# A change to a kernel

A Trainium2 kernel in raw Bass. Each change is traced through the code before it is run; then its result is given, and at the end why.

## The inputs

From the reference program:

~~~python
kernel_name = 'mk_gnn_ffn_d2_gnn_r8_4e0767'
~~~

The reference program's inputs, by name, type and shape:

~~~text
x: float32 [1250, 512]
src: int32 [20000]
dst: int32 [20000]
edge_attr_4: float32 [20000, 4]
edge_attr_8: float32 [20000, 8]
edge_weight: float32 [20000]
L0_gnn_weight: float32 [512, 512]
L0_gnn_bias: float32 [512]
L0_ffn_ln1_g: float32 [512]
L0_ffn_ln1_b: float32 [512]
L0_ffn_wq: float32 [512, 512]
L0_ffn_wk: float32 [512, 512]
L0_ffn_wv: float32 [512, 512]
L0_ffn_wo: float32 [512, 512]
L0_ffn_ln2_g: float32 [512]
L0_ffn_ln2_b: float32 [512]
L0_ffn_wr: float32 [512, 64]
L0_ffn_w1: float32 [64, 512, 256]
L0_ffn_b1: float32 [64, 256]
L0_ffn_w2: float32 [64, 256, 512]
L0_ffn_b2: float32 [64, 512]
L1_gnn_W_up0: float32 [128, 128]
L1_gnn_W_up1: float32 [128, 128]
L1_gnn_W_mlp1: float32 [8, 64]
L1_gnn_W_mlp2: float32 [64, 64]
L1_gnn_W_mlp3: float32 [64, 64]
L1_gnn_W_mlp4: float32 [64, 512]
L1_gnn_W_out0: float32 [256, 128]
L1_gnn_W_out1: float32 [256, 128]
L1_ffn_router_w1: float32 [128, 512]
L1_ffn_router_b1: float32 [128]
L1_ffn_router_w2: float32 [8, 128]
L1_ffn_router_b2: float32 [8]
L1_ffn_norm_s_w: float32 [512]
L1_ffn_norm_s_b: float32 [512]
L1_ffn_norm_t_w: float32 [512]
L1_ffn_norm_t_b: float32 [512]
L1_ffn_sp_in_w: float32 [4, 1536, 512]
L1_ffn_sp_in_b: float32 [4, 1536]
L1_ffn_sp_out_w: float32 [4, 512, 512]
L1_ffn_sp_out_b: float32 [4, 512]
L1_ffn_tq_w: float32 [4, 512, 512]
L1_ffn_tq_b: float32 [4, 512]
L1_ffn_tk_w: float32 [4, 512, 512]
L1_ffn_tk_b: float32 [4, 512]
L1_ffn_tv_w: float32 [4, 512, 512]
L1_ffn_tv_b: float32 [4, 512]
L1_ffn_tp_w: float32 [4, 512, 512]
L1_ffn_tp_b: float32 [4, 512]
L1_ffn_cross_in_w: float32 [1536, 512]
L1_ffn_cross_in_b: float32 [1536]
L1_ffn_cross_out_w: float32 [512, 512]
L1_ffn_cross_out_b: float32 [512]
L1_ffn_norm_mlp_w: float32 [512]
L1_ffn_norm_mlp_b: float32 [512]
L1_ffn_mlp_w1: float32 [2048, 512]
L1_ffn_mlp_b1: float32 [2048]
L1_ffn_mlp_w2: float32 [512, 2048]
L1_ffn_mlp_b2: float32 [512]
~~~

## The kernel

This version passes the check below. Parts that the changes do not touch are left out, as marked.

~~~python
from contextlib import ExitStack, contextmanager
import numpy as np
import concourse.bass as bass
from concourse import mybir
F32 = mybir.dt.float32
BF16 = mybir.dt.bfloat16
I32 = mybir.dt.int32
U32 = mybir.dt.uint32
ALU = mybir.AluOpType
ACT = mybir.ActivationFunctionType
AX = mybir.AxisListType.X
N = 1250
D = 512
TN = 125
NT = N // TN
DC = D // 128
E = 20000
EC = E // TN
# ... lines 19 to 34 left out
EXPERTS = 64
# ... lines 36 to 53 left out
def stage(nc, *names, carried=()):
    sems = [nc.alloc_semaphore(f"{n}_{nc.next_id()}") for n in names]
    with nc.Block() as block:
        yield (block, *sems)
    nc.clear_and_free_semaphores(sems + list(carried))
    nc.all_engine_barrier()
class Chain:
    def __init__(self, eng, sem):
        self.eng, self.sem, self.n = eng, sem, 0
    def mark(self, ins):
        self.n += 1
        ins.then_inc(self.sem, 1)
# ... lines 66 to 68 left out
    def join(self):
        self.eng.wait_ge(self.sem, self.n)
# ... lines 71 to 75 left out
def make_constants(nc, c):
    with stage(nc, "made", "loaded") as (block, made, loaded):
        @block.sync
        def _(sp):
            sp.dma_start(c.pcol[:, :], c.pcol_d).then_inc(loaded, 16)
            sp.wait_ge(loaded, 16)
        @block.gpsimd
        def _(pool):
            own = Chain(pool, made)
            pool.memset(c.ident[:, :], 0.0).then_inc(made, 1)
            pool.memset(c.lower[:, :], 1.0).then_inc(made, 1)
            pool.memset(c.ones[:, :], 1.0).then_inc(made, 1)
# ... lines 88 to 92 left out
            own.join()
            own.mark(pool.affine_select(out=c.ident[:, :], in_=c.ident[:, :], compare_op=ALU.not_equal,
                                        fill=1.0, base=0, pattern=[[-1, 128]], channel_multiplier=1))
            own.mark(pool.affine_select(out=c.lower[:, :], in_=c.lower[:, :], compare_op=ALU.is_gt,
                                        fill=0.0, base=0, pattern=[[1, 128]], channel_multiplier=-1))
            own.mark(pool.affine_select(out=c.causal[:, :], in_=c.causal[:, :], compare_op=ALU.is_ge,
                                        fill=-3.0e38, base=0, pattern=[[-1, 2 * TN]], channel_multiplier=1))
# ... lines 100 to 106 stand in the diff
        double = keep is not None
        stats = c.stats if counted else sb("ln_stats", [TN, NT, 6])
        mv = sb("ln_mv", [TN, NT, 2])
        root, second = (sb(f"ln_{n}", [TN, NT]) for n in ("root", "second"))
        first, shift = (keep[:, 0, :], keep[:, 1, :]) if double else (sb("ln_first", [TN, NT])[:, :], None)
        ps = ctx.enter_context(nc.psum_tensor(f"ln_ps_{nc.next_id()}", [128, 8, 512], F32))
        BANKS = 6
        groups = [range(0, 4), range(4, 8), range(8, NT)]
        turns = [(g, k) for g in range(len(groups)) for k in range(DC)]
        on_dve = lambda n: len(targets) > 1 or turns[n][1] < (3 if double else 2)
        on_act = lambda n: len(targets) > 1 or not on_dve(n)
        dve_by = lambda n: sum(1 for m in range(n) if on_dve(m))
        act_by = lambda n: sum(1 for m in range(n) if on_act(m))
        if router:
            w1_d, w2_d, b2_d, picked = router
            w1, w2, b2 = sb("ro_w1", [128, DC, 128]), sb("ro_w2", [128, 8]), sb("ro_b2", [1, 8])
            pooled, hid = sb("ro_pool", [128, DC]), sb("ro_h", [128, 1])
            row = sb("ro_row", [1, 4, 8])
            top, pad, idx = sb("ro_top", [1, 2, 8]), sb("ro_pad", [1, 2, 8]), sb("ro_idx", [1, 2, 8], U32)
# ... lines 126 to 134 stand in the diff
                if router:
                    sp.dma_start(w1[:, :, :], w1_d).then_inc(router_in, 16)
                    sp.dma_start(w2[:, :], w2_d).then_inc(router_in, 16)
                    sp.dma_start(b2[:, :], b2_d).then_inc(router_in, 16)
                if x_out is not None:
                    for to, of in in_two(tiles_of(x_out), x[:, :, :]):
                        sp.dma_start(to, of).then_inc(stored, 16)
                    n += 32
                if next_in is not None:
                    next_in(sp, ahead_in)
                if last_out is not None:
                    sp.wait_ge(normed, NT)
                    for to, of in in_two(tiles_of(last_out), z[:, :, :]):
                        sp.dma_start(to, of).then_inc(z_at[1], 16)
                if n:
                    sp.wait_ge(stored, n)
            def copied(eng, n, act):
# ... lines 152 to 156 left out
                if act:
                    eng.activation(d[:, k, lo:hi], src, ACT.Identity, bias=shift_by[:, k:k + 1], scale=gain[:, k:k + 1])\
                        .then_inc(act_copied, 1)
                else:
                    if len(targets) > 1:
                        eng.wait_ge(act_copied, act_by(n + 1))
                    eng.tensor_scalar(d[:, k, lo:hi], src, gain[:, k:k + 1], shift_by[:, k:k + 1], ALU.mult, ALU.add)\
                        .then_inc(dve_copied, 1)
            @block.vector
            def _(dve):
# ... lines 167 to 190 left out
                if router:
                    own.mark(dve.tensor_reduce(shifts[:, :], shift, AX, ALU.add))
                    dve.tensor_scalar(weight[:, :], first, c.mean_col[0:TN, :], None, ALU.mult).then_inc(weighed, 1)
                    own.join()
                    own.mark(dve.tensor_scalar(spread[:, :], c.iota[0:TN, 0:128], 0.0, shifts[:, :], ALU.mult, ALU.add))
                for i in range(NT):
                    dve.tensor_scalar(z[:, i, :], x[:, i, :], mv[:, i, 0:1], rate[:, i:i + 1], ALU.subtract, ALU.mult)\
                        .then_inc(normed, 1)
# ... lines 199 to 204 stand in the diff
                    dve.tensor_copy(mean[:, :], ps[0:1, BANKS, :]).then_inc(mean_out, 1)
                    dve.wait_ge(pool_turned, 1)
                    dve.tensor_copy(pooled[:, :], ps[:, BANKS + 1, 8:8 + DC]).then_inc(pool_ready, 1)
                    dve.wait_ge(l_sum, 1)
                    dve.wait_ge(router_in, 48)
                    own.step(dve.tensor_tensor(row[:, 2, :], ps[0:1, BANKS + 1, 128:136], b2[:, :], ALU.add))
                    own.step(dve.tensor_reduce(row[:, 3, 0:1], row[:, 2, :], AX, ALU.max))
                    dve.tensor_scalar(row[:, 0, :], row[:, 2, :], row[:, 3, 0:1], None, ALU.subtract).then_inc(shifted, 1)
                    dve.wait_ge(exps, 1)
# ... lines 214 to 217 left out
                    own.join()
# ... lines 219 to 223 left out
                    own.join()
                    own.step(dve.tensor_copy(picked[:, :], idx[:, :, 0]))
            @block.scalar
            def _(act):
                for k in range(2 if double else 1):
                    act.wait_ge(var, k + 1)
                    act.activation(root[:, :], root[:, :], ACT.Sqrt).then_inc(rooted, 1)
                for n in range(len(turns)):
                    if on_act(n):
                        copied(act, n, True)
                if router:
                    act.wait_ge(h_sum, 1)
                    act.activation(hid[:, :], ps[:, BANKS + 1, 0:1], ACT.Gelu, bias=c.pcol[:, PCOL["rt_b1"]]).then_inc(h_ready, 1)
                    act.wait_ge(shifted, 1)
# ... lines 238 to 244 stand in the diff
                    pe.wait_ge(normed, groups[g][-1] + 1)
                    for m, i in enumerate(groups[g]):
                        ins = pe.transpose(ps[:, n % BANKS, TN * m:TN * m + TN], z[:, i, 128 * k:128 * k + 128],
                                           c.ident[0:TN, 0:TN])
                    ins.then_inc(turned, 1)
                    if router and n < NT:
                        if n == 0:
                            pe.wait_ge(weighed, 1)
# ... lines 253 to 258 stand in the diff
                        pe.matmul(ps[:, BANKS + 1, 8 + k:9 + k], mean[:, 128 * k:128 * k + 128], c.ident[0:1, 0:1],
                                  start=True, stop=False)
                        ins = pe.matmul(ps[:, BANKS + 1, 8 + k:9 + k], spread[:, :], c.mean_col[0:TN, :], start=False, stop=True)
                    ins.then_inc(pool_turned, 1)
                    pe.wait_ge(pool_ready, 1)
                    pe.wait_ge(router_in, 48)
                    for k in range(DC):
                        ins = pe.matmul(ps[:, BANKS + 1, 0:1], w1[:, k, :], pooled[:, k:k + 1], start=(k == 0), stop=(k == DC - 1))
                    ins.then_inc(h_sum, 1)
                    pe.wait_ge(h_ready, 1)
                    pe.matmul(ps[0:1, BANKS + 1, 128:136], hid[:, :], w2[:, :], start=True, stop=True).then_inc(l_sum, 1)
def mlp(nc, c, src_t, w1_d, w2_d, b1, b2_d, res, part_d, out_d):
    F32R = mybir.dt.float32r
    groups = [range(0, 6), range(6, NT)]
# ... lines 273 to 277 left out
    with ExitStack() as ctx:
        sb = lambda name, shape, dt=F32: ctx.enter_context(nc.sbuf_tensor(f"{name}_{nc.next_id()}", shape, dt))
# ... lines 280 to 286 left out
        part = sb("ml_part", [TN, NT, D])
        b2 = sb("ml_b2", [TN, D])
        ph = ctx.enter_context(nc.psum_tensor(f"ml_ph_{nc.next_id()}", [128, 2, 512], F32))
        py = ctx.enter_context(nc.psum_tensor(f"ml_py_{nc.next_id()}", [128, 6, 512], F32))
        with stage(nc, "w_in0", "w_in1", "parts_in", "with_part", "with_bias", "s_high", "s_low", "w_high", "w_low",
# ... lines 292 to 318 left out
            def _(pool):
                pool.wait_ge(h_made, 1)
                pool.dma_start(b2[:, :], b2_d.to_broadcast((TN, D))).then_inc(parts_in, 16)
                for to, of in in_two(part[:, :, :], tiles_of(part_d)):
                    pool.dma_start(to, of).then_inc(parts_in, 16)
                pool.wait_ge(parts_in, 48)
                for i in range(NT):
                    pool.wait_ge(h_made, i + 3)
                    pool.tensor_tensor(res[:, i, :], res[:, i, :], part[:, i, :], ALU.add).then_inc(with_part, 1)
                    pool.wait_ge(with_part, i + 1)
                    pool.tensor_tensor(res[:, i, :], res[:, i, :], b2[:, :], ALU.add).then_inc(with_bias, 1)
                    pool.wait_ge(with_bias, i + 1)
            @block.tensor
            def _(pe):
                for n in range(len(CH) + 1):
                    if n < len(CH):
# ... lines 335 to 351 left out
                        ins.then_inc(h_sum, 1)
                    if n >= 1:
# ... lines 354 to 357 left out
                        if o == 0 and g == 1:
                            pe.wait_ge(finished, len(groups[0]))
# ... lines 360 to 366 left out
            def _(act):
# ... lines 368 to 377 left out
                for n, (g, o) in enumerate(CH):
                    if n + 1 < len(CH):
                        split(n + 1)
                    act.wait_ge(h_sum, n + 1)
# ... lines 382 to 421 left out
def attention(nc, c, q_src, kv_src, out_t, wq_d, wk_d, wv_d, bq_d, bk_d, scratch, causal=False, pick=None, send=None,
# ... lines 423 to 428 left out
    with ExitStack() as ctx:
        new = lambda at: (lambda name, shape, dt=F32: at.enter_context(nc.sbuf_tensor(f"{name}_{nc.next_id()}", shape, dt)))
        sb = new(ctx)
# ... lines 432 to 436 left out
        sb = new(main)
# ... lines 438 to 442 left out
        lower = sb("at_lower", [64, 2, 2 * TN])
# ... lines 444 to 496 left out
        score = [flat[:, 0:N], flat[:, 5 * 512 - N:5 * 512]]
# ... lines 498 to 512 left out
        act_by = lambda g: sum(1 for u, n in taken[:g] if by_act(u, n))
        dve_by = lambda g: g - act_by(g)
# ... lines 515 to 521 left out
        with stage(nc, "bias_in", "bias_set", "s_high", "s_low", "w_in0", "w_in1", "w_high", "w_low", "summed", "high",
# ... lines 523 to 531 left out
            def _(sp):
# ... lines 533 to 544 left out
                for x, (ci, kind, j, n) in enumerate(items):
# ... lines 546 to 553 left out
                    dst = q_d if kind == "q" else k_d
# ... lines 555 to 590 left out
            def _(pool):
# ... lines 592 to 603 left out
                def scale(x):
# ... lines 605 to 608 left out
                    dst = out_t[:, j, lo:hi].rearrange("q (i p) -> q i p", p=TN)
# ... lines 610 to 803 left out
            def _(dve):
# ... lines 805 to 884 left out
                for s in range(NU + 5):
# ... lines 886 to 899 left out
                    if sum_at(s) >= 0:
# ... lines 901 to 903 left out
                        dst = out_t[64 * h:64 * h + 64, j, TN * i:TN * i + 2 * TN]
# ... lines 905 to 913 left out
                dst = out_t[:, j, lo:hi].rearrange("q (i p) -> q i p", p=TN)
# ... lines 915 to 949 left out
def out_tokens(nc, c, o_t, w, y, before_d, keep, bias_d=None):
    F32R = mybir.dt.float32r
    with ExitStack() as ctx:
        sb = lambda name, shape, dt=F32: ctx.enter_context(nc.sbuf_tensor(f"{name}_{nc.next_id()}", shape, dt))
# ... lines 954 to 958 left out
        ps = ctx.enter_context(nc.psum_tensor(f"ot_ps_{nc.next_id()}", [128, 8, 512], F32))
# ... lines 960 to 964 left out
            def _(sp):
                if bias is not None:
                    sp.dma_start(bias[:, :], bias_d.to_broadcast((TN, D))).then_inc(bias_in, 16)
                for to, of in in_two(res[:, 0:4, :], tiles_of(before_d)[:, 0:4, :]):
                    sp.dma_start(to, of).then_inc(res_in, 16)
                for to, of in in_two(res[:, 4:NT, :], tiles_of(before_d)[:, 4:NT, :]):
                    sp.dma_start(to, of).then_inc(res_in2, 16)
            if bias is not None:
                @block.gpsimd
                def _(pool):
                    pool.wait_ge(bias_in, 16)
                    for i in range(NT):
                        pool.wait_ge(normed, i + 1)
                        pool.tensor_tensor(res[:, i, :], res[:, i, :], bias[:, :], ALU.add).then_inc(with_bias, 1)
                    pool.wait_ge(with_bias, NT)
            @block.scalar
            def _(act):
                high(act)
                for i in range(NT):
                    act.wait_ge(res_in if i < 4 else res_in2, 32)
                    act.activation(res[:, i, :], res[:, i, :], ACT.Identity, bias=keep[:, 1, i:i + 1], scale=keep[:, 0, i:i + 1])\
                        .then_inc(normed, 1)
            @block.tensor
            def _(pe):
                for i in range(NT):
                    n = min(i // 4, 2)
                    if i >= 8:
                        pe.wait_ge(added, i - 7)
                    terms = [(a, b, k) for a, b in ((o_hi, w_hi), (o_lo, w_hi), (o_hi, w_lo)) for k in range(DC)]
                    for t, (a, b, k) in enumerate(terms):
                        if i % 4 == 0:
                            pe.wait_ge(o_low if a is o_lo else o_high, DC * n + k + 1)
                        if i == 0:
                            pe.wait_ge(w_low if b is w_lo else w_high, k + 1)
                        ins = pe.matmul(ps[0:TN, i % 8, :], a[:, k, TN * i:TN * i + TN], b[:, k, :],
                                        start=(t == 0), stop=(t == len(terms) - 1))
                    ins.then_inc(summed, 1)
            @block.vector
            def _(dve):
                low(dve)
                low_o(dve, 1)
                for i in range(NT):
                    if i == 2:
                        low_o(dve, 2)
                    dve.wait_ge(summed, i + 1)
                    if bias is not None:
                        dve.wait_ge(with_bias, i + 1)
                    else:
                        dve.wait_ge(normed, i + 1)
                    dve.tensor_tensor(y[:, i, :], ps[0:TN, i % 8, :], res[:, i, :], ALU.add).then_inc(added, 1)
                    dve.wait_ge(added, i + 1)
                    dve.bn_stats(c.stats[:, i, :], y[:, i, :]).then_inc(counted, 1)
                dve.wait_ge(counted, NT)
def out_features(nc, c, o_t, w, next_in, residual_d=None):
    F32R = mybir.dt.float32r
    with ExitStack() as ctx:
        sb = lambda name, shape, dt=F32: ctx.enter_context(nc.sbuf_tensor(f"{name}_{nc.next_id()}", shape, dt))
# ... lines 1022 to 1025 left out
        ps = ctx.enter_context(nc.psum_tensor(f"of_ps_{nc.next_id()}", [128, 8, 512], F32))
# ... lines 1027 to 1033 left out
            def _(sp):
                if res is not None:
                    for n, (a, b) in enumerate(CHUNKS):
                        sp.dma_start(res[:, :, a:b], residual_d[:, :, a:b]).then_inc(res_in[n], 16)
                next_in(sp, ahead_in)
            @block.scalar
            def _(act):
                high(act)
            @block.tensor
            def _(pe):
                for x, (n, o) in enumerate(items):
                    ca, cb = CHUNKS[n]
                    if x >= 8:
                        pe.wait_ge(added, x - 7)
                    terms = [(a, b, k) for a, b in ((o_hi, w_hi), (o_lo, w_hi), (o_hi, w_lo)) for k in range(DC)]
                    for t, (a, b, k) in enumerate(terms):
                        if o == 0:
                            pe.wait_ge(o_low if a is o_lo else o_high, DC * n + k + 1)
                        if x == 0:
                            pe.wait_ge(w_low if b is w_lo else w_high, k + 1)
                        ins = pe.matmul(ps[:, x % 8, 0:cb - ca], b[:, k, 128 * o:128 * o + 128], a[:, k, ca:cb],
                                        start=(t == 0), stop=(t == len(terms) - 1))
                    ins.then_inc(summed, 1)
# ... lines 1057 to 1094 left out
        self.dve_sem, self.counted, self.hot_sem, self.off, self.shares, self.unit = dve_sem, counted, hot, off, shares, unit
# ... lines 1096 to 1115 left out
        for to, of in in_two(self.key[:, :], key_d.rearrange("(p t) -> p t", p=TN)):
# ... lines 1117 to 1127 left out
    def count_all(self, pe, c, ps, some=range(4), at=lambda n: n):
# ... lines 1129 to 1131 left out
    def count_before(self, pe, c, ps, some=range(4), at=lambda n: n + 4):
# ... lines 1133 to 1135 left out
    def take_counts(self, dve, own, ps, n, at=lambda n: n):
# ... lines 1137 to 1160 left out
    def ranks(self, dve, own, ps, n, at=lambda n: n + 4):
# ... lines 1162 to 1192 left out
def first_layer(nc, c, a, support_d, table1_d, rows1, slots1, off0, off1, base0, base1, acc):
    with ExitStack() as ctx:
        sb = lambda name, shape, dt=F32: ctx.enter_context(nc.sbuf_tensor(f"{name}_{nc.next_id()}", shape, dt))
# ... lines 1196 to 1200 left out
        part, tile = sb("so_part", [TN, EC]), sb("so_tile", [TN, EC])
# ... lines 1202 to 1204 left out
        near, by = sb("so_near", [128, NS]), sb("so_by", [128, NS])
# ... lines 1206 to 1212 left out
        ps = ctx.enter_context(nc.psum_tensor(f"so_ps_{nc.next_id()}", [128, 8, 512], F32))
        row3 = lambda d: d.rearrange("(p t) c -> p (t c)", p=TN)
        edges_in = lambda name: a[name].rearrange("(p t) -> p t", p=TN)
        with stage(nc, "key0_in", "key1_in", "loaded", "own", "hot0", "counted0", "hot1", "counted1", "taken_counts", "packed1", "zeroed", "filled",
# ... lines 1217 to 1340 left out
            def _(act):
# ... lines 1342 to 1350 left out
                def keep(i):
# ... lines 1352 to 1368 left out
                def weigh(t):
# ... lines 1370 to 1374 left out
                    act.activation(to_tile[:, t % SORT, 1, :], only[:, t % SORT, :], ACT.Copy, scale=weight[:, t:t + 1])\
                        .then_inc(weighed, 1)
# ... lines 1377 to 1379 left out
                def scale_hots(n):
                    act.wait_ge(plain_ready, n + 1)
                    for i in range(SOME * n, SOME * n + SOME):
                        if i >= HOT:
                            act.wait_ge(summed, i - HOT + 1)
                        act.activation(hot[:, i % HOT, :], plain[:, i % HOT, :], ACT.Copy, scale=by[:, i:i + 1])\
                            .then_inc(hot_ready, 1)
# ... lines 1387 to 1403 left out
            def _(dve):
# ... lines 1405 to 1420 left out
                dve.scalar_tensor_tensor(shift[:, :], mv[:, :, 0], -1.0, root[:, :], ALU.mult, ALU.mult).then_inc(shifted, 1)
# ... lines 1422 to 1454 left out
                def hots(i):
                    if i >= HOT:
                        dve.wait_ge(hot_ready, i - HOT + SOME)
# ... lines 1458 to 1461 left out
                def ranked(k):
# ... lines 1463 to 1466 left out
                    if k == 9:
# ... lines 1468 to 1470 left out
                        dve.engine_nop().then_inc(taken_counts, 3)
                    if k == 13:
                        two.take_counts(dve, own, ps, 3, turn_bank)
                        own.join()
                        dve.engine_nop().then_inc(taken_counts, 1)
# ... lines 1476 to 1478 left out
                    if k == 17:
# ... lines 1480 to 1482 left out
                        dve.engine_nop().then_inc(taken_counts, 2)
# ... lines 1484 to 1503 left out
                for i in range(NS + 4):
# ... lines 1505 to 1509 left out
                    if t >= 0:
# ... lines 1511 to 1514 left out
                        for n in range(2):
# ... lines 1516 to 1518 left out
                            dst = acc[:, bass.ds(at, 1), half].rearrange("p a b -> p (a b)")
                            dve.tensor_tensor(dst, dst, ps[0:TN, 4 + t % 4, half], ALU.add).then_inc(added, 1)
                    if chunk_at(i) is not None:
                        chunk(ES + SOME * chunk_at(i))
                    second(i)
# ... lines 1524 to 1533 stand in the diff
        idx = sb("rt_idx", [TN, NT, 8], U32)
# ... lines 1535 to 1540 stand in the diff
        keep = sb("rt_keep", [TN, 2, NT])
        place = sb("rt_place", [TN, 2, NT, CAP])
        named = sb("rt_named", [TN, 2, NT, EXPERTS])
        spread = sb("rt_spread", [TN, NT, EXPERTS])
# ... lines 1545 to 1553 stand in the diff
                for to, of in in_two(part, tiles_of(part_d)):
                    sp.dma_start(to, of).then_inc(part_in, 16)
                for e in range(LENT):
                    for n in range(2):
                        load_expert(sp, experts, n, e, e, fetched)
                sp.wait_ge(z_stored, 32)
                for e in range(LENT, SLOTS):
                    load_expert(sp, experts, 0, e, e, fetched)
                sp.wait_ge(both_in, NT)
# ... lines 1563 to 1587 stand in the diff
                                    start=(n == 0), stop=(n == 2 * NT - 1))
                ins.then_inc(tokens, 1)
                pe.wait_ge(spread_ready, 1)
# ... lines 1591 to 1595 left out
                for i in range(NT):
# ... lines 1597 to 1599 left out
                    pe.matmul(ps[0:TN, 6 + i % 2, :], spread_t[:, i, :], b2[:, :], start=True, stop=True).then_inc(biased, 1)
            @block.scalar
            def _(act):
                act.wait_ge(shifted, 1)
                act.activation(probs[:, :, :], logit[:, :, :], ACT.Exp).then_inc(exps, 1)
                for n in range(-(-NT // 4)):
                    m = min(4, NT - 4 * n)
                    act.wait_ge(turned, n + 1)
                    act.activation(spread_t[:, 4 * n:4 * n + m, :],
                                   ps[0:EXPERTS, turn_bank[n], 0:TN * m].rearrange("p (a b) -> p a b", b=TN), ACT.Copy)\
                        .then_inc(copied, 1)
            @block.vector
            def _(dve):
# ... lines 1613 to 1624 stand in the diff
                own.step(dve.tensor_reduce(total, probs[:, :, :], AX, ALU.add))
                own.step(dve.reciprocal(inv, total))
                own.step(dve.tensor_tensor(probs[:, :, :], probs[:, :, :], bc(inv, EXPERTS), ALU.mult))
                for i in range(NT):
                    own.mark(dve.max(top[:, i, :], probs[:, i, :]))
                own.join()
# ... lines 1631 to 1634 left out
                for k in range(2):
                    own.mark(dve.tensor_copy(expert[:, k, :], idx[:, :, k]))
                    own.mark(dve.tensor_tensor(gate[:, k, :], top[:, :, k], pair, ALU.mult))
                own.join()
                count = lambda n: c.iota[0:TN, 0:n].unsqueeze(1).to_broadcast((TN, NT, n))
                for k in range(2):
# ... lines 1641 to 1647 stand in the diff
                                             .rearrange("p (a b) -> p a b", b=EXPERTS)))
                own.join()
                for k in range(2):
# ... lines 1651 to 1655 left out
                own.join()
                dve.engine_nop().then_inc(named_ready, 1)
                own.step(dve.tensor_scalar(keep[:, :, :], pos[:, :, :], float(CAP), None, ALU.is_lt))
                own.mark(dve.tensor_tensor(gate[:, :, :], gate[:, :, :], keep[:, :, :], ALU.mult))
                own.step(dve.tensor_scalar(pos[:, :, :], pos[:, :, :], float(CAP - 1), None, ALU.min))
                own.step(dve.scalar_tensor_tensor(y_row[:, :, :], expert[:, :, :], float(CAP), pos[:, :, :],
                                                  ALU.mult, ALU.add))
                for k, dst in enumerate((spread, mine)):
# ... lines 1664 to 1669 stand in the diff
                    dve.wait_ge(both_in, i + 1)
                    dve.wait_ge(biased, i + 1)
                    dve.tensor_tensor(acc[:, i, :], acc[:, i, :], ps[0:TN, 6 + i % 2, :], ALU.add).then_inc(kept, 1)
                own.join()
                dve.wait_ge(kept, NT)
def load_expert(sp, experts, n, slot, e, sem):
    ring, w_d = experts[n], experts[2 + n]
    src = w_d.rearrange("e (k p) f -> p e k f", p=128)[:, bass.ds(e, 1), :, :].rearrange("p e k f -> p (e k) f")
    sp.dma_start(ring[:, slot, :, :], src).then_inc(sem, 16)
def run_experts(nc, c, z_d, slot_tok, experts, y_d, y_row, table_d, up_d, w_d, e):
# ... lines 1680 to 1683 left out
    with ExitStack() as ctx:
        sb = lambda name, shape, dt=F32: ctx.enter_context(nc.sbuf_tensor(f"{name}_{nc.next_id()}", shape, dt))
# ... lines 1686 to 1693 left out
        py = ctx.enter_context(nc.psum_tensor(f"mo_py_{nc.next_id()}", [128, 2, 512], F32))
        with stage(nc, "ready") as (block, ready):
            @block.vector
            def _(dve):
                dve.tensor_copy(ids[:, :], slot_tok[:, :]).then_inc(ready, 1)
                dve.memset(x_t[:, :, :, :], 0.0).then_inc(ready, 1)
                dve.wait_ge(ready, 2)
        with stage(nc, "turned", "xt_ready", "h_sum", "h_ready", "y_sum", "y_ready", "y0", "y1", "zeroed", "table_in", "wts",
# ... lines 1702 to 1725 left out
            def _(pool):
                for e in range(EXPERTS + XS):
                    if e < EXPERTS:
                        if e >= XS:
                            pool.wait_ge(turned, e - XS + 1)
                        pool.indirect_dma_start(x[:, e % XS, :], None, z_d,
                                                bass.IndirectOffsetOnAxis(ap=ids[:, e:e + 1], axis=0))\
                            .then_inc(x_in[e % XS], 16)
                    if e >= XS:
                        f = e - XS
                        pool.wait_ge(y_ready, f + 1)
                        pool.dma_start(y_d[bass.ds(f, 1), :, :].rearrange("e s d -> (e s) d"),
                                       y[:, f % 2, :]).then_inc(stores[f % 2], 16)
                for s in stores:
                    pool.wait_ge(s, 16 * EXPERTS // 2)
            @block.tensor
            def _(pe):
                for e in range(EXPERTS + 2):
# ... lines 1744 to 1751 left out
                    if 1 <= e <= EXPERTS:
# ... lines 1753 to 1756 left out
                        if f >= 2:
                            pe.wait_ge(h_ready, f - 1)
# ... lines 1759 to 1763 left out
                        ins.then_inc(h_sum, 1)
                    if e >= 2:
                        f = e - 2
                        pe.wait_ge(h_ready, f + 1)
# ... lines 1768 to 1774 left out
            def _(act):
                for e in range(EXPERTS + 1):
                    if e < EXPERTS:
                        act.wait_ge(turned, e + 1)
                        if e >= 2:
                            act.wait_ge(h_sum, e - 1)
# ... lines 1781 to 1785 left out
                    if e >= 1:
                        f = e - 1
                        act.wait_ge(h_sum, f + 1)
# ... lines 1789 to 1793 left out
                        ins.then_inc(h_ready, 1)
            @block.vector
            def _(dve):
                for f in range(EXPERTS):
                    dve.wait_ge(y_sum, f + 1)
                    if f >= 2:
                        dve.wait_ge(stores[f % 2], 16 * (f // 2))
                    dve.tensor_copy(y[:, f % 2, :], py[0:CAP, f % 2, :]).then_inc(y_ready, 1)
                    if f == 0:
                        dve.tensor_copy(e.ids[:, :, :], y_row[:, :, :]).then_inc(kept, 1)
                    if f == 2:
                        dve.memset(e.w1[:, :, :], 0.0).then_inc(zeroed, 1)
                        dve.memset(e.w2[:, :], 0.0).then_inc(zeroed, 1)
                    if f == 20:
                        dve.wait_ge(table_in, 16)
                        dve.tensor_copy(e.attr, e.edges[:, :, 8:16]).then_inc(kept, 1)
                dve.wait_ge(kept, 2)
                dve.wait_ge(zeroed, 2)
def combine_and_edges(nc, c, y_d, gate, acc, nodes_d, e, w4_d, h_d):
# ... lines 1813 to 1815 left out
    HW = W // 2
# ... lines 1817 to 1821 left out
    with ExitStack() as ctx:
        sb = lambda name, shape, dt=F32: ctx.enter_context(nc.sbuf_tensor(f"{name}_{nc.next_id()}", shape, dt))
# ... lines 1824 to 1833 left out
        both = sb("em_both", [128, 2, 4, HW], F32R)
        ps = ctx.enter_context(nc.psum_tensor(f"em_ps_{nc.next_id()}", [128, 8, 512], F32))
# ... lines 1836 to 1843 left out
            def _(sp):
                for n in range(2):
                    sp.dma_start(e.w4[64 * n:64 * n + 64, :], w4_d).then_inc(w4_in, 16)
                for g in range(GROUPS):
                    for m in range(4):
                        q = 2 * (m % 2) + m // 2
                        sp.wait_ge(low, 4 * g + m + 1)
                        sp.dma_start(h_d[g, :, q * HW:(q + 1) * HW], both[:, g % 2, q, :].bitcast(F32)).then_inc(st[g % 2], 16)
                    for i in pair_of(g + 3, TURN):
                        sp.wait_ge(up_out, i + 1)
                        for to, of in in_two(tiles_of(nodes_d)[:, i, :], up_y[:, i, :]):
                            sp.dma_start(to, of).then_inc(nodes_out, 16)
                sp.wait_ge(st0, 64 * ((GROUPS + 1) // 2))
                sp.wait_ge(st1, 64 * (GROUPS // 2))
                sp.wait_ge(w4_in, 32)
                sp.wait_ge(nodes_out, 32 * NT)
            @block.gpsimd
            def _(pool):
                for i in range(NT):
                    if i >= GOT:
                        pool.wait_ge(added, 4 * ((i - GOT) // 2 + 1))
                    for k in range(2):
                        pool.indirect_dma_start(got[:, i % GOT, k, :], None, rows,
                                                bass.IndirectOffsetOnAxis(ap=ids[:, k, i:i + 1], axis=0))\
                            .then_inc(got_s[i % GOT], 16)
# ... lines 1869 to 2026 left out
def graph_sum1(nc, c, edges, w4, tile_base, nodes_d, h_d, out0_d, out1_d, x):
    F32R = mybir.dt.float32r
    HR, GR, MR, OR, AHEAD, FIRST = 3, 10, 4, 6, 5, 4
    with ExitStack() as ctx:
        sb = lambda name, shape, dt=F32: ctx.enter_context(nc.sbuf_tensor(f"{name}_{nc.next_id()}", shape, dt))
        acc = sb("g1_acc", [TN, NT, 2 * D])
        wo = sb("g1_wo", [128, 2, 2, 128])
        with ExitStack() as inner:
# ... lines 2035 to 2044 left out
            with stage(nc, "h_first", "w4_high", "w4_low", "wo_in", "zeroed", "made_plain", "made_hot", "weighed",
# ... lines 2046 to 2146 left out
                def _(dve):
# ... lines 2148 to 2150 left out
                    for s in range(NS1 + 6):
# ... lines 2152 to 2157 left out
                        if 0 <= i < NS1:
                            dve.wait_ge(weighed, i + 1)
# ... lines 2160 to 2179 left out
                        if t >= 0:
# ... lines 2181 to 2188 left out
                            dst = acc[:, bass.ds(at, 1), D * half:D * half + D].rearrange("p a b -> p (a b)")
                            dve.tensor_tensor(dst, dst, pm[0:TN, 2 * (q % 2) + half, :], ALU.add).then_inc(added, 1)
# ... lines 2191 to 2195 left out
        with stage(nc, "turned", "copied", "summed", "left", "added", "counted") as (
# ... lines 2197 to 2219 left out
            def _(act):
                for i in range(NT):
                    act.wait_ge(turned, i + 1)
                    if i >= 2:
                        act.wait_ge(summed, i - 1)
                    for k in range(8):
                        ins = act.activation(acc_t[:, i % 2, k, :], p8[:, 2 * (i % 2) + k // 4, TN * (k % 4):TN * (k % 4) + TN],
                                             ACT.Copy, scale=gain * (3 ** -0.5 if k == 7 else 1.0))
                    ins.then_inc(copied, 1)
            @block.vector
            def _(dve):
                for i in range(NT):
                    dve.wait_ge(summed, i + 1)
                    dve.tensor_tensor(x[:, i, 0:128], x[:, i, 0:128], po[0:TN, i % 2, 0:128], ALU.add).then_inc(left, 1)
                    xm = x[:, i, 128:512].rearrange("p (v m) -> p m v", m=3)
                    dve.tensor_tensor(xm, xm, po[0:TN, i % 2, 128:512].rearrange("p (m v) -> p m v", m=3),
                                      ALU.add).then_inc(added, 1)
                    dve.wait_ge(left, i + 1)
                    dve.wait_ge(added, i + 1)
                    dve.bn_stats(c.stats[:, i, :], x[:, i, :]).then_inc(counted, 1)
                dve.wait_ge(counted, NT)
def program(nc, a, out):
# ... lines 2242 to 2245 left out
    with ExitStack() as ctx:
        sb = lambda name, shape, dt=F32: ctx.enter_context(nc.sbuf_tensor(name, shape, dt))
# ... lines 2248 to 2250 left out
        c.lower = sb("lower", [128, 128], BF16)
        c.ones = sb("ones", [128, 128], BF16)
# ... lines 2253 to 2268 left out
        support, x1, z2 = (rows(n) for n in ("support", "x1", "z2"))
# ... lines 2270 to 2273 left out
        with ExitStack() as layer0:
            s0 = lambda name, shape, dt=F32: layer0.enter_context(nc.sbuf_tensor(name, shape, dt))
            rows1, slots1 = s0("rows1", [TN, EC, ROW]), s0("slots1", [TN, EC], I32)
            with hold() as x_sb:
                first_layer(nc, c, a, support, table1, rows1, slots1, off0, off1, base0, base1, x_sb)
                s_t = s0("s0_t", [128, DC, N])
                keep0 = s0("keep0", [TN, 2, NT])
                halves = [lambda e, half, w=a[f"L0_ffn_w{n}"]: kview(w)[:, :, 256 * half:256 * half + 256] for n in "qkv"]
                normalize(nc, c, x_sb, x_out=x1, keep=keep0, targets=[(s_t, col("ln1_g"), col("ln1_b"))],
                          next_in=load_first(c, halves[1]))
            late0, late1 = ExitStack(), ExitStack()
            late = [None, None]
            def out0(wo):
                late[0] = late0.enter_context(hold())
                out_tokens(nc, c, s_t, wo, late[0], x1, keep0)
            attention(nc, c, s_t, s_t, s_t, *halves, None, None, scratch, send=(table1, rows1, slots1),
                      early=lambda e: kview(a["L0_ffn_wo"]), after=out0, ahead=True)
            x_sb = late[0]
            y_row, gate = s0("y_row", [TN, 2, NT]), s0("gate", [TN, 2, NT])
# ... lines 2293 to 2296 left out
            flat = s_t[:, :, :].rearrange("p k n -> p (k n)")
            e.edges = flat[:, 0:NS1 * ROW].rearrange("p (t c) -> p t c", c=ROW)
            e.attr = flat[:, NS1 * ROW:NS1 * (ROW + 8)].rearrange("p (t c) -> p t c", c=8)
            with ExitStack() as moe:
# ... lines 2301 to 2306 stand in the diff
                experts = (*ring, a["L0_ffn_w1"], a["L0_ffn_w2"])
                z_stored = nc.alloc_semaphore(f"z_stored_{nc.next_id()}")
                def load_router(sp, sem):
                    sp.dma_start(wr[:, :, :], kview(a["L0_ffn_wr"])).then_inc(sem, 16)
# ... lines 2311 to 2318 stand in the diff
            h_d = dram("h_edges", [GROUPS, 128, G1E * TE])
            combine_and_edges(nc, c, y_moe, gate, x_sb, nodes, e, a["L1_gnn_W_mlp4"], h_d)
            graph_sum1(nc, c, e.edges, e.w4, base1, nodes, h_d, a["L1_gnn_W_out0"], a["L1_gnn_W_out1"], x_sb)
        x4 = rows("x4")
        t_d = dram("t_rows", [128, DC, N])
        with ExitStack() as acts:
            s_t = acts.enter_context(nc.sbuf_tensor("s1_t", [128, DC, N], F32))
            keep1 = acts.enter_context(nc.sbuf_tensor("keep1", [TN, 2, NT], F32))
            with nc.sbuf_tensor("t1_t", [128, DC, N], F32) as t_t:
                normalize(nc, c, x_sb, x_out=x4, keep=keep1, counted=True,
                          targets=[(s_t, col("ns_w"), col("ns_b")), (t_t, col("nt_w"), col("nt_b"))],
                          router=(kview(a["router_w1"]), a["router_w2"], a["router_b2"], picked))
# ... lines 2331 to 2355 left out
                x_sb = late[1]
# ... lines 2357 to 2400 left out
~~~

## The check

Each version is built for the chip and then run in the instruction-level simulator with its race detector on. The run must end, and the outputs must be finite and agree with the reference within bounds. A version can fail by a data race, a semaphore race, a deadlock, NaN or inf, wrong values, a read of memory that it has not written, or a refusal by the build. The simulator fills memory that was never written with NaN and refuses most reads of bytes that still belong to an earlier tile.

## Change 1, to the kernel above

~~~diff
--- before.py
+++ after.py
@@ -100,7 +100,7 @@
             own.mark(pool.tensor_copy(c.iota[:, :], c.iota_i[:, :]))
             own.mark(pool.tensor_copy(c.node[:, :], c.node_i[:, :]))
             own.join()
-def normalize(nc, c, x, x_out=None, last_out=None, keep=None, targets=(), router=None, counted=False, next_in=None, z_at=None):
+def normalize(nc, c, x, x_out=None, last_out=None, keep=None, targets=(), router=None, counted=False, next_in=None, z_at=None, score=None):
     with ExitStack() as ctx:
         sb = lambda name, shape, dt=F32: ctx.enter_context(nc.sbuf_tensor(f"{name}_{nc.next_id()}", shape, dt))
         z = sb("ln_z", [TN, NT, D]) if z_at is None else z_at[0]
@@ -126,9 +126,9 @@
             shifts, weight, spread = sb("ro_shifts", [TN, 1]), sb("ro_weight", [TN, NT]), sb("ro_spread", [TN, 128])
             mean = sb("ro_mean", [1, D])
         with stage(nc, "own", "var", "rooted", "normed", "turned", "act_copied", "dve_copied", "stored",
-                   "router_in", "weighed", "pool_sum", "mean_out", "pool_turned", "pool_ready", "ahead_in", "h_sum", "h_ready", "l_sum", "shifted", "exps") as (
+                   "router_in", "weighed", "pool_sum", "mean_out", "pool_turned", "pool_ready", "ahead_in", "h_sum", "h_ready", "l_sum", "shifted", "exps", "scored") as (
                 block, own_s, var, rooted, normed, turned, act_copied, dve_copied, stored, router_in, weighed,
-                pool_sum, mean_out, pool_turned, pool_ready, ahead_in, h_sum, h_ready, l_sum, shifted, exps):
+                pool_sum, mean_out, pool_turned, pool_ready, ahead_in, h_sum, h_ready, l_sum, shifted, exps, scored):
             @block.sync
             def _(sp):
                 n = 0
@@ -199,6 +199,13 @@
                 for n in range(len(turns)):
                     if on_dve(n):
                         copied(dve, n, False)
+                if score is not None:
+                    for i in range(0, NT, 8):
+                        m = min(8, NT - i)
+                        dve.wait_ge(scored, i + m)
+                        own.mark(dve.tensor_copy(score[1][:, i:i + m, :], ps[0:TN, BANKS + i // 8, 0:EXPERTS * m]
+                                                 .rearrange("p (a b) -> p a b", b=EXPERTS)))
+                    own.join()
                 if router:
                     own.join()
                     dve.wait_ge(pool_sum, 1)
@@ -238,7 +245,21 @@
                     act.activation(row[:, 1, :], row[:, 0, :], ACT.Exp).then_inc(exps, 1)
             @block.tensor
             def _(pe):
+                def score_group(g):
+                    done = DC * (g + 1)
+                    pe.wait_ge(act_copied, act_by(done))
+                    pe.wait_ge(dve_copied, dve_by(done))
+                    for i in groups[g]:
+                        for k in range(DC):
+                            ins = pe.matmul(ps[0:TN, BANKS + i // 8, EXPERTS * (i % 8):EXPERTS * (i % 8) + EXPERTS],
+                                            targets[0][0][:, k, TN * i:TN * i + TN], score[0][:, k, :],
+                                            start=(k == 0), stop=(k == DC - 1))
+                        ins.then_inc(scored, 1)
                 for n, (g, k) in enumerate(turns):
+                    if score is not None and k == 0 and g >= 2:
+                        if g == 2:
+                            pe.wait_ge(ahead_in, 16)
+                        score_group(g - 2)
                     if n >= BANKS:
                         pe.wait_ge(act_copied, act_by(n - BANKS + 1))
                         pe.wait_ge(dve_copied, dve_by(n - BANKS + 1))
@@ -253,6 +274,9 @@
                         ins = pe.matmul(ps[0:1, BANKS, :], weight[:, n:n + 1], x[:, n, :], start=(n == 0), stop=(n == NT - 1))
                         if n == NT - 1:
                             ins.then_inc(pool_sum, 1)
+                if score is not None:
+                    for g in range(len(groups) - 2, len(groups)):
+                        score_group(g)
                 if router:
                     pe.wait_ge(mean_out, 1)
                     for k in range(DC):
@@ -1524,10 +1548,9 @@
                 dve.wait_ge(added, 2 * NS)
                 dve.wait_ge(placed, 1)
                 own.join()
-def route_tokens(nc, c, xn_t, wr, b2, slot_tok, y_row, gate, part_d, acc, part, z_stored, experts):
+def route_tokens(nc, c, logit, b2, slot_tok, y_row, gate, part_d, acc, part, z_stored, experts):
     with ExitStack() as ctx:
         sb = lambda name, shape, dt=F32: ctx.enter_context(nc.sbuf_tensor(f"{name}_{nc.next_id()}", shape, dt))
-        logit = sb("rt_logit", [TN, NT, EXPERTS])
         probs = sb("rt_probs", [TN, NT, EXPERTS])
         small = sb("rt_small", [TN, 4, NT])
         top = sb("rt_top", [TN, NT, 8])
@@ -1535,6 +1558,7 @@
         expert = sb("rt_expert", [TN, 2, NT])
         hot = sb("rt_hot", [TN, 2, NT, EXPERTS], BF16)
         both = sb("rt_both", [TN, NT, EXPERTS], BF16)
+        prior = sb("rt_prior", [TN, NT, EXPERTS], BF16)
         before = sb("rt_before", [TN, NT, EXPERTS])
         mine = sb("rt_mine", [TN, NT, EXPERTS])
         pos = sb("rt_pos", [TN, 2, NT])
@@ -1545,9 +1569,9 @@
         spread_t = sb("rt_spreadt", [EXPERTS, NT, TN])
         ps = ctx.enter_context(nc.psum_tensor(f"rt_ps_{nc.next_id()}", [128, 8, 512], F32))
         turn_bank = (0, 1, 5)
-        with stage(nc, "own", "logits", "shifted", "exps", "hot_ready", "ranked", "named_ready", "tokens",
+        with stage(nc, "own", "shifted", "exps", "hot_ready", "prior_ready", "ranked", "named_ready", "tokens",
                    "spread_ready", "turned", "copied", "biased", "kept", "part_in", "both_in", "fetched", carried=(z_stored,)) as (
-                block, own_s, logits, shifted, exps, hot_ready, ranked, named_ready, tokens, spread_ready,
+                block, own_s, shifted, exps, hot_ready, prior_ready, ranked, named_ready, tokens, spread_ready,
                 turned, copied, biased, kept, part_in, both_in, fetched):
             @block.sync
             def _(sp):
@@ -1563,25 +1587,17 @@
                 for e in range(LENT, SLOTS):
                     load_expert(sp, experts, 1, e, e, fetched)
                 sp.wait_ge(fetched, 32 * SLOTS)
-            @block.gpsimd
-            def _(pool):
-                pool.wait_ge(part_in, 32)
-                for i in range(NT):
-                    pool.tensor_tensor(acc[:, i, :], acc[:, i, :], part[:, i, :], ALU.add).then_inc(both_in, 1)
-                    pool.wait_ge(both_in, i + 1)
             @block.tensor
             def _(pe):
-                for i in range(NT):
-                    for k in range(DC):
-                        ins = pe.matmul(ps[0:TN, i // 8, EXPERTS * (i % 8):EXPERTS * (i % 8) + EXPERTS],
-                                        xn_t[:, k, TN * i:TN * i + TN], wr[:, k, :], start=(k == 0), stop=(k == DC - 1))
-                    ins.then_inc(logits, 1)
+                halves = [(2, 0, 8), (3, 8, NT)]
+                line = lambda v, a, b: v[:, a:b, :].rearrange("p a b -> p (a b)")
                 pe.wait_ge(hot_ready, 1)
-                for i in range(NT):
-                    dst = ps[0:TN, 2 + i // 8, EXPERTS * (i % 8):EXPERTS * (i % 8) + EXPERTS]
-                    for j in range(i):
-                        pe.matmul(dst, c.ones[0:TN, 0:TN], both[:, j, :], start=(j == 0), stop=False)
-                    pe.matmul(dst, c.lower[0:TN, 0:TN], both[:, i, :], start=(i == 0), stop=True).then_inc(ranked, 1)
+                for n, a, b in halves:
+                    pe.matmul(ps[0:TN, n, 0:EXPERTS * (b - a)], c.lower[0:TN, 0:TN], line(both, a, b), start=True, stop=False)
+                pe.wait_ge(prior_ready, NT)
+                for n, a, b in halves:
+                    pe.matmul(ps[0:TN, n, 0:EXPERTS * (b - a)], c.ones[0:TN, 0:TN], line(prior, a, b), start=False, stop=True)\
+                        .then_inc(ranked, 1)
                 pe.wait_ge(named_ready, 1)
                 for n in range(2 * NT):
                     ins = pe.matmul(ps[0:CAP, 4, 0:EXPERTS], place[:, n % 2, n // 2, :], named[:, n % 2, n // 2, :],
@@ -1613,12 +1629,9 @@
                 own = Chain(dve, own_s)
                 peak, total, inv, pair = (small[:, n, :] for n in range(4))
                 bc = lambda a, n: a.unsqueeze(2).to_broadcast((TN, NT, n))
-                dve.wait_ge(logits, NT)
-                for i in range(0, NT, 8):
-                    m = min(8, NT - i)
-                    own.mark(dve.tensor_copy(logit[:, i:i + m, :], ps[0:TN, i // 8, 0:EXPERTS * m]
-                                             .rearrange("p (a b) -> p a b", b=EXPERTS)))
-                own.join()
+                def add_part(i):
+                    dve.tensor_tensor(acc[:, i, :], acc[:, i, :], part[:, i, :], ALU.add).then_inc(both_in, 1)
+                own.mark(dve.memset(prior[:, 0, :], 0.0))
                 own.step(dve.tensor_reduce(peak, logit[:, :, :], AX, ALU.max))
                 dve.tensor_tensor(logit[:, :, :], logit[:, :, :], bc(peak, EXPERTS), ALU.subtract).then_inc(shifted, 1)
                 dve.wait_ge(exps, 1)
@@ -1641,7 +1654,16 @@
                     own.mark(dve.tensor_tensor(hot[:, k, :, :], count(EXPERTS), bc(expert[:, k, :], EXPERTS), ALU.is_equal))
                 own.join()
                 dve.tensor_tensor(both[:, :, :], hot[:, 0, :, :], hot[:, 1, :, :], ALU.add).then_inc(hot_ready, 1)
-                dve.wait_ge(ranked, NT)
+                dve.wait_ge(hot_ready, 1)
+                dve.tensor_copy(prior[:, 1, :], both[:, 0, :]).then_inc(prior_ready, 1)
+                for i in range(2, NT):
+                    dve.wait_ge(prior_ready, i - 1)
+                    dve.tensor_tensor(prior[:, i, :], prior[:, i - 1, :], both[:, i - 1, :], ALU.add).then_inc(prior_ready, 1)
+                dve.engine_nop().then_inc(prior_ready, 1)
+                dve.wait_ge(part_in, 32)
+                for i in range(2):
+                    add_part(i)
+                dve.wait_ge(ranked, 2)
                 for i in range(0, NT, 8):
                     m = min(8, NT - i)
                     own.mark(dve.tensor_copy(before[:, i:i + m, :], ps[0:TN, 2 + i // 8, 0:EXPERTS * m]
@@ -1664,6 +1686,8 @@
                     own.mark(dve.tensor_tensor(dst[:, :, :], hot[:, k, :, :], bc(gate[:, k, :], EXPERTS), ALU.mult))
                 own.join()
                 dve.tensor_tensor(spread[:, :, :], spread[:, :, :], mine[:, :, :], ALU.add).then_inc(spread_ready, 1)
+                for i in range(2, NT):
+                    add_part(i)
                 dve.wait_ge(tokens, 1)
                 own.mark(dve.tensor_copy(slot_tok[:, :], ps[0:CAP, 4, 0:EXPERTS]))
                 for i in range(NT):
@@ -2301,6 +2325,7 @@
                 s2 = lambda name, shape: moe.enter_context(nc.sbuf_tensor(name, shape, F32))
                 slot_tok = s2("slot_tok", [CAP, EXPERTS])
                 wr, b2 = s2("rt_w", [128, DC, EXPERTS]), s2("rt_b2", [EXPERTS, D])
+                logit = s2("rt_logit", [TN, NT, EXPERTS])
                 ring = s2("w1_ring", [128, SLOTS, DC, FF]), s2("w2_ring", [128, SLOTS, FF // 128, D])
                 lent = [r[0:TN, LENT:SLOTS, :, :].rearrange("p s k f -> p (s k f)").rearrange("p (i d) -> p i d", d=D)
                         for r in ring]
@@ -2311,8 +2336,8 @@
                     sp.dma_start(b2[:, :], a["L0_ffn_b2"]).then_inc(sem, 16)
                     sp.wait_ge(sem, 32)
                 normalize(nc, c, x_sb, last_out=z2, counted=True, targets=[(s_t, col("ln2_g"), col("ln2_b"))],
-                          next_in=load_router, z_at=(lent[0], z_stored))
-                route_tokens(nc, c, s_t, wr, b2, slot_tok, y_row, gate, x1, x_sb, lent[1], z_stored, experts)
+                          next_in=load_router, z_at=(lent[0], z_stored), score=(wr, logit))
+                route_tokens(nc, c, logit, b2, slot_tok, y_row, gate, x1, x_sb, lent[1], z_stored, experts)
                 run_experts(nc, c, z2, slot_tok, experts, y_moe, y_row, table1, [a["L1_gnn_W_up0"], a["L1_gnn_W_up1"]],
                             [a[f"L1_gnn_W_mlp{n}"] for n in (1, 2, 3)], e)
             nodes = rows("nodes")
~~~

### Trace

1. The hunks, in order.
   - `normalize` gains `score=None`.
   - The stage gains the semaphore `scored`.
   - The vector block copies PSUM banks 6 and 7 into `score[1]`.
   - The tensor block gains `score_group`, with a wait `pe.wait_ge(ahead_in, 16)`, and calls it inside and after the turn loop.
   - `route_tokens` loses `xn_t`, `wr` and its own `logit`, and gains `prior` (bf16, [125, 10, 64]).
   - Its stage loses `logits` and gains `prior_ready`.
   - Its gpsimd block is removed and its PE rank matmuls are rewritten in two halves, banks 2 and 3.
   - Its vector block gains `add_part`, a `prior` memset, a prefix chain and `ranked` at 2.
   - `program` allocates `logit` and passes `(wr, logit)`.

2. Shapes and banks in `normalize`. Transposes use `ps[:, n % BANKS, ...]` with `BANKS = 6`, so banks 0 to 5. Scores use `BANKS + i // 8`: tiles 0 to 7 in bank 6 at columns 0, 64, ..., 448 (512 fp32, one full bank), tiles 8 and 9 in bank 7 at columns 0 and 64. The call has no router, so the router's use of banks 6 and 7 is absent. Each tile's four matmuls run from `start=(k == 0)` to `stop=(k == 3)` before the next tile starts. Per the Trainium skill's PSUM page, the next start clears bits and not data, so finished columns stay. This closes.

3. Are the transposed features written before the score matmuls read them? With `keep` None and one target, `on_dve` holds for k = 0, 1 and `on_act` for k = 2, 3. Group 0: `done = 4`, waits act 2 and dve 2. Group 1: 8, waits 4 and 4. Group 2: 12, waits 6 and 6. Group 0 is scored at n = 8, when transposes 0 to 7 have been issued, so copies 0 to 3 can proceed. Groups 1 and 2 come after the loop. There is no cycle here, and each read stands behind its writers' full counts.

4. Does the score evacuation collide with PE? DVE waits `scored` 8 before reading bank 6. By then PE has completed all bank 6 scores and may write only bank 7. The second copy waits 10. `own.join()` ends the pair. Different banks at each moment, so no collision.

5. Who writes `wr`, and what orders that before the first score matmul? The writer is `sp.dma_start(wr[:, :, :], kview(a["L0_ffn_wr"])).then_inc(sem, 16)`. The very next line is `sp.dma_start(b2[:, :], a["L0_ffn_b2"]).then_inc(sem, 16)`, and only then `sp.wait_ge(sem, 32)`. The line numbers leave no hidden line between the two transfers: the definition and the `wr` transfer end at 2310, and the diff's context starts at 2311 with the `b2` transfer. `next_in(sp, ahead_in)` passes `ahead_in` as `sem`.

6. Values of `ahead_in`. Two transfers are in flight, each adding 16, total 32. The earlier use waited for 32, which only both transfers together can give. The new wait is `if g == 2: pe.wait_ge(ahead_in, 16)`. Can 16 be met by anything other than all of `wr`? The Trainium skill's DMA page says each participating engine posts its own +1, that completion is not in order for one issuing engine, and that when two transfers in flight share one semaphore a wait for the first 16 can pass on a mixture of both. `b2` is [64, 512], `wr` is [128, 4, 64]; with both on 16 engines, 8 increments of each give 16 while half the engines still owe data for `wr`.

7. Does anything else hold PE until `wr` has landed? Before `score_group(0)` PE waits on `normed`, `act_copied` and `dve_copied`; none of these comes from the sync queue after `next_in`. The sync engine's own wait for 32 orders its later z stores, which PE does not wait for. So `wr` is ordered before `pe.matmul(... score[0][:, k, :] ...)` only through the ambiguous 16. In practice the loads probably land long before turn 8, but that is timing and not an order. The suspicion stands: a wait that different increments can meet.

8. Rank matmuls. `halves` gives bank 2 for tiles 0 to 7 (512 columns) and bank 3 for 8 to 9 (128 columns). Each bank has one group: `lower` starts it and `ones` times `prior` ends it. `prior[:, i]` is the sum of `both[:, j]` for j < i, equal to the old inner loop. The values are counts of at most 9 per partition, exact in bf16. DVE waits `ranked` 2, the two increments issued. Values agree.

9. `prior_ready` counts. The copy for i = 1 gives 1, the loop i = 2 to 9 gives 8 more, the nop gives the tenth; PE waits `NT` = 10. Inside the loop i = 2 waits 1, i = 5 waits 4, i = 9 waits 8, each exactly the preceding result. The tenth count needs the add for i = 9 as well, because all ten are required. `prior[:, 0]` is memset under `own.mark`, and its count is in the chain that the later `own.join()` drains before `hot_ready`.

10. Removed gpsimd block. It held `part_in` at 32 and the increments of `both_in`. `add_part` now runs on DVE after `dve.wait_ge(part_in, 32)`: trips 0 and 1 before `ranked`, trips 2 to 9 before `tokens`. `both_in` still reaches 10, so sync's `both_in` wait is satisfied before the lent slots are refilled, and DVE waits `both_in` i + 1 before its second add into `acc`. PE's `tokens` depends on earlier vector steps only. No deadlock follows.

11. Space and operands. `logit` costs 10 × 64 × 4 = 2560 bytes per partition, now also held through `normalize` and `run_experts`; `prior` costs 1280. The total cannot be formed from the printed lines. All new vector operands are SBUF, or one PSUM source, and legal.

12. Weighing. The riskiest new access is the PE read of `wr` behind `ahead_in` at 16. Its ambiguity is structural and does not depend on the schedule, so a race detector should report the wait when it is met with both transfers outstanding. The same gap is also an unordered read of `wr`, but the cause and the first thing met is the partial wait on a shared DMA semaphore. The forecast is a semaphore race.

Verdict before the run: it fails with a semaphore race (chance of passing: 10 in 100).

### Result

The version failed with a semaphore race.

~~~text
SemaphoreRace: PE (I-14847) waits for semaphore $115 ahead_in_14723 >= 16, which can be met by SP (I-14733) (incremented it to 16) and also by SP (I-14734) (incremented it to 32): on hardware the wait may pass after either.
~~~

## Trying a fix

Steps 5 to 7 found it: PE's `pe.wait_ge(ahead_in, 16)` is the reported wait, and SP's I-14733 (to 16) and I-14734 (to 32) are the `wr` and `b2` transfers. PE must wait for both, so the threshold becomes 32, as in `load_router`.

~~~diff
--- before.py
+++ after.py
@@ -259,5 +259,5 @@
                     if score is not None and k == 0 and g >= 2:
                         if g == 2:
-                            pe.wait_ge(ahead_in, 16)
+                            pe.wait_ge(ahead_in, 32)
                         score_group(g - 2)
                     if n >= BANKS:
~~~

Only the two router loads raise `ahead_in`, so 32 needs both and leaves no increment that could stand in for another. Neither load waits on PE, so no cycle arises. The remaining risk is a fault the first one hid: the `prior_ready` chain and the accumulation in banks 2 and 3 have not yet been checked by a run. Recounted, those counts close, so a pass is likely. Chance of passing: 88 in 100.

The patched version passed the check.

The run confirms that 32 removes the reported race and that the version passes as a whole, its build included; it was not run on a chip. The patch cures the fault and keeps all of the change. The score matmuls now also wait for `b2`, which they do not read. A semaphore for `wr` alone would order them without that wait.

## Why change 1 failed

The deciding rule is on the Trainium skill's DMA page: the engines that carry a transfer finish independently, so with two transfers in flight on one semaphore a wait for the first 16 can pass before the first one has landed.

Before the change PE had no wait on `ahead_in`: the score matmuls stood in `route_tokens`, in a later stage, behind the wait for 32 in `load_router`.

A chip could be harmed too: by the page's rule the matmuls may read `wr` before it lands.

The trace in hindsight. The forecast of a semaphore race was right, and steps 5 to 7 decided it.

Recounted, these hold: 16 + 16 = 32; `scored` reaches 8, then 10; `prior_ready` is 1 + 8 + 1 = 10; `logit` is 2560 bytes per partition and `prior` 1280.

The unordered read of `wr` noted in step 12 has the same cause, and the wait for 32 in the patched version removes it. Step 11 could form no space total; the patched version shows that the build accepts the buffers. It also shows that the rewritten rank counts and `add_part` pass the check as part of the whole, though no run tested them alone.

To carry over. When a change adds a wait on a semaphore that an existing loader already increments, count every DMA that can be in flight on it when the wait is met: if more than one was issued with no wait between them, a wait on that semaphore proves that any one of them has landed only at their full sum.
